# A change to a kernel

A Trainium2 kernel in raw Bass. Each change is traced through the code before it is run; then its result is given, and at the end why.

## The inputs

The reference program's inputs, by name, type and shape:

~~~text
x: float32 [3072, 128]
adj: float32 [3072, 3072]
L0_gnn_w_h: float32 [384, 128]
L0_gnn_w_hf: float32 [256, 128]
L0_gnn_wq: float32 [2, 128, 128]
L0_gnn_wk: float32 [2, 128, 128]
L0_gnn_wv: float32 [2, 128, 128]
L0_gnn_ffn_w: float32 [2, 128, 128]
L0_gnn_ffn_b: float32 [2, 128]
L1_gnn_W0: float32 [3, 128, 128]
L1_gnn_b0: float32 [128]
L1_gnn_W1: float32 [3, 128, 128]
L1_gnn_b1: float32 [128]
~~~

## The kernel

This version passes the check below. Parts that the changes do not touch are left out, as marked.

~~~python
from contextlib import ExitStack
import concourse.bass as bass
from concourse import mybir
P = 128
F32 = mybir.dt.float32
F32R = mybir.dt.float32r
BF16 = mybir.dt.bfloat16
U32 = mybir.dt.uint32
ALU = mybir.AluOpType
ACT = mybir.ActivationFunctionType
AX_X = mybir.AxisListType.X
N = 3072
TW = 512
TILES = N // TW
BLOCKS = N // P
BPT = TW // P
CH = 2
CW = CH * TW
CHUNKS = BLOCKS // CH
RAWS = 6
SPLITS = 4
HEADS = 2
DH = P // HEADS
LAYERS = 2
SLOTS = 3
BANKS = 8
TOP = 3
GATHERS = 10
POOL_MIXES = 18
CREDIT = 1
KB = 1024
def tile(t, shift=0):
    return bass.ds((t + shift) * TW, TW)
def cols(ap, n=P):
    return ap.rearrange("p (j k) -> p j k", k=n)
def gnn_kernel(nc, x_rows_d, x_cols_d, adj_t, w_h, w_hf, wq, wk, wv, ffn_w, ffn_b, cheb_w, cheb_b, out):
    with ExitStack() as ctx:
        def sb(name, width, dt=F32):
            return ctx.enter_context(nc.sbuf_tensor(name, [P, width], dt))
        def sem(name):
            return ctx.enter_context(nc.semaphore(name))
        def sems(name, n):
            return [sem(f"{name}{i}") for i in range(n)]
        ps = ctx.enter_context(nc.psum_tensor("ps", [P, BANKS * TW], F32))
        def bank(k):
            return ps[:, k * TW:(k + 1) * TW]
        plane_x = sb("plane_x", N)
        plane_y = sb("plane_y", N + TW)
        wh_s = sb("wh_s", 3 * P)
        whf_s = sb("whf_s", 2 * P)
        wq_s = sb("wq_s", LAYERS * P)
        wk_s = sb("wk_s", LAYERS * P)
        wv_s = sb("wv_s", LAYERS * P)
# ... lines 54 to 61 left out
        sum_stage = sb("sum_stage", TW)
        y_stage = sb("y_stage", TW)
        relu_stage = sb("relu_stage", TW)
        exp_stage = sb("exp_stage", TW)
        turn_stage = sb("turn_stage", TW)
# ... lines 67 to 70 left out
        squares = sb("squares", BLOCKS)
        inv_norm = sb("inv_norm", BLOCKS)
# ... lines 73 to 81 left out
        def at(name, kb, width, dt=F32):
            return nc.alloc_sbuf_tensor_at(name, [P, width], dt, offset=base + kb * KB)
        k_split = [[at(f"k_split{b}{h}", 36 * b + 12 * h, N, F32R) for h in range(HEADS)] for b in range(LAYERS)]
        v_rows = [at(f"v_rows{b}", 36 * b + 24, N) for b in range(LAYERS)]
# ... lines 86 to 94 left out
        y_rows = at("y_rows", 0, N)
        unit_hi, unit_lo = at("unit_hi", 12, N, F32R), at("unit_lo", 24, N, F32R)
# ... lines 97 to 107 left out
        y_dram = nc.dram_tensor("y_scratch", [N, P], F32)
# ... lines 109 to 117 left out
        agg_kept, gate_ready, gate_relu, gated = sem("agg_kept"), sem("gate_ready"), sem("gate_relu"), sem("gated")
        h2_ready, y0_kept, y0_cols = sem("h2_ready"), sem("y0_kept"), sem("y0_cols")
        kv_ready, k0_hi, k0_lo, v0_kept = sem("kv_ready"), sem("k0_hi"), sem("k0_lo"), sem("v0_kept")
        scores_ready, tanh_done, probs_used = sem("scores_ready"), sem("tanh_done"), sem("probs_used")
        att_kept = sem("att_kept")
        side_ready, side_done = sem("side_ready"), sem("side_done")
        relu_kept, k_hi_kept, q_hi_kept = sem("relu_kept"), sem("k_hi_kept"), sem("q_hi_kept")
        y_squared = sem("y_squared")
        y_out, x_again = sem("y_out"), sem("x_again")
        sum_eps, fl_kept = sem("sum_eps"), sem("fl_kept")
        unit_staged, unit_turned = sem("unit_staged"), sem("unit_turned")
        unit_hi_kept, unit_lo_kept = sem("unit_hi_kept"), sem("unit_lo_kept")
        block_staged, cos_ready, cos_kept = sem("block_staged"), sem("cos_ready"), sem("cos_kept")
        exp_done, top_done, index_done = sem("exp_done"), sem("top_done"), sem("index_done")
        gathered = sems("gathered", BLOCKS)
# ... lines 133 to 148 left out
            x1_turned: CREDIT, x1_cols: CREDIT, a_turned: CREDIT, a_cols_kept: CREDIT, a_lo_kept: CREDIT,
            h_staged: CREDIT, h_turned: CREDIT, h_lo_kept: CREDIT, out_free: CREDIT,
        }
        def job_f(b, tau):
            return 2 + 4 * tau if b == 0 else 27 + 3 * tau
        first_q = [0, 22]
        last_f0 = 23
        block = ctx.enter_context(nc.Block())
        def chunk_no(n_pass, t, c):
            return CHUNKS * TILES * n_pass + c + t * CHUNKS
        def split_no(n_pass, t, c):
            whole = n_pass > 1 or (n_pass == 1 and not (isinstance(t, int) and t == 0))
            return chunk_no(n_pass, t, c) - (CHUNKS if whole else 0)
        def tile_done(n_pass, tau):
            return SPLITS + CHUNKS * (TILES * n_pass + 1) + tau * CHUNKS
        def is_kept(n_pass, c):
            return n_pass > 0 and c == CHUNKS - 1
        def raw_chunk(n_pass, t, c):
            if is_kept(n_pass, c):
                return adj_kept[:, bass.ds(t * CW, CW)]
            return (raws_front if n_pass == 0 else raws_cheb)[c % RAWS][:, :]
        def loads_before(n_pass, c):
            last = CHUNKS - 1 - c % RAWS == CHUNKS - RAWS
            per_tile = CHUNKS // RAWS
            if n_pass == 0 or not last:
                return per_tile * TILES * n_pass + c // RAWS, per_tile
            return per_tile * TILES + (per_tile - 1) * TILES * (n_pass - 1), per_tile - 1
        def wait_chunk(engine, n_pass, t, c):
            before, per_tile = loads_before(n_pass, c)
            if not is_kept(n_pass, c):
                engine.wait_ge(adj_in[c % RAWS], 16 * (before + 1) + t * (16 * per_tile))
            elif n_pass == 1:
                engine.wait_ge(kept_in, 16 + t * 16)
        @block.sync
        def _(sp):
            def load(n_pass, t, c):
                if n_pass == 1 and isinstance(t, int) and RAWS <= t * CHUNKS + c < RAWS + CHUNKS:
                    sp.wait_ge(chunk_used, SPLITS + chunk_no(n_pass, t, c) - RAWS + 1)
                else:
                    sp.wait_ge(lo_kept, split_no(n_pass, t, c) + 1)
                sp.dma_start(raw_chunk(n_pass, t, c), adj_t[:, bass.ds(t * (BLOCKS * TW) + c * CW, CW)]).then_inc(
                    kept_in if is_kept(n_pass, c) else adj_in[c % RAWS], 16)
            sp.dma_start(wh_s[:, :], w_h).then_inc(loaded_first, 16)
            for t in range(TILES):
                sp.dma_start(plane_x[:, t * TW:(t + 1) * TW], x_cols_d[:, t * TW:(t + 1) * TW]).then_inc(x_in[t], 16)
            sp.dma_start(xh[:, :, 0:P], cols(x_rows_d)).then_inc(rows_in, 16)
            for n_pass in range(1 + 2 * LAYERS):
                if n_pass == 1:
                    sp.wait_ge(y_out, 16)
                    sp.wait_ge(unit_staged, TILES)
                if n_pass == 1:
                    for c in range(2 * CHUNKS):
                        if c == CHUNKS - 1:
                            sp.wait_ge(index_done, 2 + BLOCKS)
                            sp.wait_ge(exp_done, 2 + BLOCKS)
                        load(n_pass, c // CHUNKS, c % CHUNKS)
                with sp.Fori(2 if n_pass == 1 else 0, TILES) as t:
# ... lines 206 to 209 left out
        def _(pool):
# ... lines 211 to 215 left out
            pool.affine_select(out=ident[:, :], in_=ident[:, :], compare_op=ALU.not_equal, fill=1.0, base=0,
                               pattern=[[-1, P]], channel_multiplier=1).then_inc(ident_set, 1)
            pool.memset(plane_y[:, N:N + TW], 0.0).then_inc(consts_set, 1)
            def inv_root(dst, src, width):
                return pool.tensor_tensor(out=dst, in0=src, in1=half_power[:, 0:1].to_broadcast([P, width]),
                                          op=ALU.pow)
            pool.wait_ge(consts_set, 2)
            pool.wait_ge(uc_summed, BLOCKS // 2)
            inv_root(inv_norm[:, :], squares[:, :], BLOCKS).then_inc(norm_kept, 1)
            pool.wait_ge(side_done, job_f(1, TILES - 1) + 2)
            pool.dma_start(y_dram[:, :].rearrange("(j p) d -> p j d", p=P), cols(y_rows[:, :])).then_inc(y_out, 16)
            pool.wait_ge(sum_eps, 1)
            inv_root(inv_norm[:, :], squares[:, :], BLOCKS).then_inc(fl_kept, 1)
            mixes = 0
            pool.wait_ge(y_out, 16)
            for j in range(BLOCKS + 8):
                q = (j - 11) // BPT
                if (j - 11) % BPT == 0 and 0 <= q < TILES:
                    pool.wait_ge(ln_var, q + 1)
                    inv_root(inv_std[:, :], var_eps[:, :], BPT).then_inc(ln_power, 1)
                if j < BLOCKS:
                    pool.wait_ge(index_done, 2 + j + 1)
# ... lines 238 to 273 left out
        def _(act):
# ... lines 275 to 277 left out
            def copy(dst, src):
                return act.activation(dst, src, ACT.Copy)
# ... lines 280 to 294 left out
            def gate_relu_of(tau):
                act.wait_ge(gate_ready, 2 * tau + CREDIT + 1)
                act.wait_ge(y0_kept, CREDIT + tau)
                act.activation(relu_stage[:, :], ps[:, tile(tau)], ACT.Relu).then_inc(gate_relu, 1)
            def y0_of(tau):
                act.wait_ge(y0_kept, CREDIT + tau + 1)
                copy(plane_y[:, tile(tau)], y_stage[:, :]).then_inc(y0_cols, 1)
            def kv0_of(tau):
                act.wait_ge(kv_ready, 2 * tau + CREDIT + 1)
                for h in range(HEADS):
                    copy(k_split[0][h][0:DH, tile(tau)], bank(7)[h * DH:(h + 1) * DH, :]).then_inc(k0_hi, 1)
                act.wait_ge(kv_ready, 2 * tau + CREDIT + 2)
                copy(v_rows[0][:, tile(tau)], ps[:, tile(tau)]).then_inc(v0_kept, 1)
# ... lines 308 to 319 left out
                        y0_of(t - 1)
                    if c == 11:
                        kv0_of(t - 1)
            gate_relu_of(TILES - 1)
            y0_of(TILES - 1)
            kv0_of(TILES - 1)
            def relu_of(b, tau, job):
                act.wait_ge(side_ready, job + 1)
                act.activation(relu_stage[:, :], bank(7), ACT.Relu, bias=ffnb_s[:, b:b + 1]).then_inc(relu_kept, 1)
            def k_hi_of(tau, job):
                act.wait_ge(side_ready, job + 1)
                for h in range(HEADS):
                    copy(k_split[1][h][0:DH, tile(tau)], bank(7)[h * DH:(h + 1) * DH, :]).then_inc(k_hi_kept, 1)
            def q_hi_of(t, job):
                act.wait_ge(side_ready, job + 1)
                for h in range(HEADS):
                    for z in range(2):
                        copy(q_hi[h][z * DH:(z + 1) * DH, tile(t)],
                             bank(7)[h * DH:(h + 1) * DH, :]).then_inc(q_hi_kept, 1)
            def tanh_tile(b, t, after):
                for g in range(BLOCKS):
                    s = g % SLOTS
                    act.wait_ge(scores_ready, BLOCKS * (TILES * b + t) + g + 1)
                    act.wait_ge(probs_used, BLOCKS * (TILES * b + t) + g + 1)
                    act.activation(probs[s], ps[:, HEADS * s * TW:HEADS * (s + 1) * TW], ACT.Tanh).then_inc(
                        tanh_done, 1)
                    after(g)
            for b in range(LAYERS):
                q_hi_of(0, first_q[b])
                def first(g):
                    if b and g == 5:
                        relu_of(0, TILES - 1, last_f0)
                    if b and g == 9:
                        k_hi_of(TILES - 1, last_f0 + 1)
                    if g == 18:
                        q_hi_of(1, 1 if b == 0 else last_f0 + 3)
                tanh_tile(b, 0, first)
                with act.Fori(1, TILES) as t:
                    def later(g):
                        f = job_f(b, t - 1)
                        if g == 5:
                            relu_of(b, t - 1, f)
                        if b == 0 and g == 9:
                            k_hi_of(t - 1, f + 1)
                        if g == 18:
                            q_hi_of(t + 1, f + (3 if b == 0 else 2))
                    tanh_tile(b, t, later)
                if b == 0:
                    act.dma_start(plane_x[:, :], x_rows_d).then_inc(x_again, 16)
            relu_of(1, TILES - 1, job_f(1, TILES - 1))
            for t in range(TILES):
                act.wait_ge(unit_turned, t + 1)
                copy(unit_hi[:, t * TW:(t + 1) * TW], bank(t)).then_inc(unit_hi_kept, 1)
            def stage_block(j, i):
                for z, unit in enumerate((unit_hi, unit_lo)):
                    ins = copy(block_split[i][:, z * P:(z + 1) * P], unit[:, bass.ds(j * P, P)].bitcast(F32))
                ins.then_inc(block_staged, 1)
            def cos_block(q, i, last=False):
                for n in range(TILES):
                    u = TILES * i + n
# ... lines 380 to 390 left out
            def top_exp(q):
                act.wait_ge(top_done, BPT * q + BPT)
                act.activation(cols(weight_e[:, :], TOP)[:, bass.ds(BPT * q, BPT), :],
                               cols(top_v[:, :], 8)[:, bass.ds(BPT * q, BPT), 0:TOP], ACT.Exp).then_inc(weight_exp, 1)
            def diff_exp(q):
                act.wait_ge(weight_diff, q + 1)
                w = weight_e[:, bass.ds(q * (BPT * TOP), BPT * TOP)]
                act.activation(w, w, ACT.Exp).then_inc(weight_exp, 1)
            def cos_tile(q, last=False):
                for i in range(BPT):
                    cos_block(q, i, last)
                    if i == 0:
                        top_exp(q - 1)
                    if i == 1:
                        diff_exp(q - 1)
            act.wait_ge(unit_lo_kept, 1)
            stage_block(0, 0)
            stage_block(1, 1)
            for i in range(BPT):
# ... lines 410 to 415 left out
            def a_stage_of(b, tau):
                act.wait_ge(chunk_used, tile_done(1 + 2 * b, tau))
                act.wait_ge(a_turned, CREDIT + TILES * b + tau)
                act.wait_ge(a_cols_kept, CREDIT + TILES * b + tau)
                copy(sum_stage[:, :], ps[:, tile(tau)]).then_inc(a_staged, 1)
            def a_hi_of(b, tau):
                act.wait_ge(a_turned, CREDIT + TILES * b + tau + 1)
                copy(a_hi[:, tile(tau)], bank(6)).then_inc(a_hi_kept, 1)
            def pos_of(b, tau):
                act.wait_ge(chunk_used, tile_done(2 + 2 * b, tau))
                act.wait_ge(h_staged, CREDIT + TILES * b + tau)
                act.activation(relu_stage[:, :], ps[:, tile(tau)], ACT.Relu, bias=chebb_s[:, b:b + 1]).then_inc(pos_kept, 1)
            def exp_of(b, tau):
                act.wait_ge(neg_kept, TILES * b + tau + 1)
                act.activation(exp_stage[:, :], exp_stage[:, :], ACT.Exp).then_inc(exp_kept, 1)
            def h_hi_of(tau):
                act.wait_ge(h_turned, CREDIT + tau + 1)
                copy(z_hi[:, tile(tau)], bank(6)).then_inc(h_hi_kept, 1)
# ... lines 434 to 466 left out
        def _(pe):
            def adj_chunk(n_pass, t, c, zh, zl, his, los):
                pe.wait_ge(lo_kept, RAWS + split_no(n_pass, t, c) + 1)
                hi, lo = his[c % SPLITS], los[c % SPLITS]
                for i in range(CH):
                    j = c * CH + i
                    zj = slice(j * P, (j + 1) * P)
                    part = slice(i * TW, (i + 1) * TW)
                    dst = ps[:, tile(t)]
                    pe.matmul(dst, zh[:, zj], hi[:, part], start=(j == 0), stop=False)
                    pe.matmul(dst, zh[:, zj], lo[:, part], start=False, stop=False)
                    mm = pe.matmul(dst, zl[:, zj], hi[:, part], start=False, stop=(j == BLOCKS - 1))
                mm.then_inc(chunk_used, 1)
# ... lines 480 to 486 left out
            def turn(dst, src):
                for q in range(BPT):
                    mm = pe.transpose(dst[:, q * P:(q + 1) * P], src[:, q * P:(q + 1) * P], ident[:, :])
                return mm
# ... lines 491 to 513 left out
            def gate_of(tau):
                pe.wait_ge(agg_kept, tau + 1)
                pe.matmul(ps[:, tile(tau)], wh_s[:, P:2 * P], plane_x[:, tile(tau)], start=True, stop=False)
                pe.matmul(ps[:, tile(tau)], whf_s[:, 0:P], sum_stage[:, :], start=False, stop=True).then_inc(
                    gate_ready, 1)
                pe.wait_ge(k0_lo, 2 * tau + CREDIT)
                pe.matmul(bank(7), whf_s[:, P:2 * P], sum_stage[:, :], start=True, stop=True).then_inc(gate_ready, 1)
            def h2_of(tau):
                pe.wait_ge(gate_relu, tau + 1)
                pe.matmul(ps[:, tile(tau)], wh_s[:, 2 * P:3 * P], plane_x[:, tile(tau)], start=True,
                          stop=True).then_inc(h2_ready, 1)
            def kv0_of(tau):
                pe.wait_ge(y0_kept, CREDIT + tau + 1)
                pe.matmul(bank(7), wk_s[:, 0:P], y_stage[:, :], start=True, stop=True).then_inc(kv_ready, 1)
                for q in range(BPT):
                    mm = pe.matmul(ps[:, bass.ds(tau * TW + q * P, P)], y_stage[:, q * P:(q + 1) * P], wv_s[:, 0:P],
                                   start=True, stop=True)
                mm.then_inc(kv_ready, 1)
# ... lines 532 to 550 left out
                    if c == 9:
                        kv0_of(t - 1)
                    adj_chunk(0, t, c, *front)
            gate_of(TILES - 1)
            h2_of(TILES - 1)
            kv0_of(TILES - 1)
            def score(b, t, g):
                pe.wait_ge(tanh_done, BLOCKS * (TILES * b + t) + g + 1)
                for h in range(HEADS):
                    dst = bank(HEADS * (g % SLOTS) + h)
                    kb = k_split[b][h][:, g * P:(g + 1) * P]
                    pe.matmul(dst, kb, q_hi[h][:, tile(t)], start=True, stop=False)
                    mm = pe.matmul(dst, kb, q_lo[h][:, tile(t)], start=False, stop=True)
                mm.then_inc(scores_ready, 1)
            def weigh(b, t, g):
                pe.wait_ge(tanh_done, SLOTS + BLOCKS * (TILES * b + t) + g + 1)
                for h in range(HEADS):
                    mm = pe.matmul(bank(6)[h * DH:(h + 1) * DH, :],
                                   v_rows[b][:, g * P + h * DH:g * P + (h + 1) * DH],
                                   probs[g % SLOTS][:, h * TW:(h + 1) * TW],
                                   start=(g == 0), stop=(g == BLOCKS - 1))
                mm.then_inc(probs_used, 1)
            def feed(b, tau, job):
                pe.wait_ge(att_kept, CREDIT + TILES * b + tau + 1)
                pe.wait_ge(side_done, job)
                pe.matmul(bank(7), ffn_s[:, b * P:(b + 1) * P], sum_stage[:, :], start=True, stop=True).then_inc(
                    side_ready, 1)
            def keys(job):
                pe.wait_ge(side_done, job)
                pe.matmul(bank(7), wk_s[:, P:2 * P], y_stage[:, :], start=True, stop=True).then_inc(side_ready, 1)
            def values(job):
                pe.wait_ge(side_done, job)
                for q in range(BPT):
                    mm = pe.matmul(bank(7)[:, q * P:(q + 1) * P], y_stage[:, q * P:(q + 1) * P], wv_s[:, P:2 * P],
                                   start=True, stop=True)
                mm.then_inc(side_ready, 1)
            def queries(b, t, job):
                if not (isinstance(job, int) and job == 0):
                    pe.wait_ge(side_done, job)
                pe.matmul(bank(7), wq_s[:, b * P:(b + 1) * P], plane_y[:, tile(t)], start=True, stop=True).then_inc(
                    side_ready, 1)
            def y_to_rows(job):
                pe.wait_ge(side_done, job)
                turn(bank(7), y_stage).then_inc(side_ready, 1)
            pe.wait_ge(k0_lo, 2 * TILES + CREDIT)
            pe.wait_ge(v0_kept, TILES)
            pe.wait_ge(y0_cols, CREDIT + TILES)
            for b in range(LAYERS):
                queries(b, 0, first_q[b])
                pe.wait_ge(side_done, first_q[b] + 1)
                score(b, 0, 0)
                score(b, 0, 1)
                for g in range(BLOCKS):
                    if b and g == 2:
                        feed(0, TILES - 1, last_f0)
                    if b and g == 6:
                        keys(last_f0 + 1)
                    if b and g == 10:
                        values(last_f0 + 2)
                    if g == 15:
                        queries(b, 1, 1 if b == 0 else last_f0 + 3)
                    if g + 2 < BLOCKS:
                        if b and g + 2 == BLOCKS - BPT:
                            pe.wait_ge(side_done, last_f0 + 3)
                        score(b, 0, g + 2)
                    if g == 0:
                        pe.wait_ge(att_kept, CREDIT + TILES * b)
                    weigh(b, 0, g)
                with pe.Fori(1, TILES) as t:
                    f = job_f(b, t - 1)
                    pe.wait_ge(side_done, f)
                    score(b, t, 0)
                    score(b, t, 1)
                    for g in range(BLOCKS):
                        if g == 2:
                            feed(b, t - 1, f)
                        if g == 6 and b == 0:
                            keys(f + 1)
                        if g == 6 and b == 1:
                            y_to_rows(f + 1)
                        if g == 10 and b == 0:
                            values(f + 2)
                        if g == 15:
                            queries(b, t + 1, f + (3 if b == 0 else 2))
                        if g + 2 < BLOCKS:
                            score(b, t, g + 2)
                        if g == 0:
                            pe.wait_ge(att_kept, CREDIT + TILES * b + t)
                        weigh(b, t, g)
            feed(1, TILES - 1, job_f(1, TILES - 1))
            y_to_rows(job_f(1, TILES - 1) + 1)
            pe.wait_ge(tanh_done, SLOTS + LAYERS * TILES * BLOCKS)
            for t in range(TILES):
                pe.wait_ge(unit_staged, t + 1)
                turn(bank(t), (relu_stage, exp_stage)[t % 2]).then_inc(unit_turned, 1)
            pe.wait_ge(unit_lo_kept, TILES)
            with pe.Fori(0, TILES) as q:
                for i in range(BPT):
                    pe.wait_ge(block_staged, BPT * q + i + 1)
# ... lines 650 to 675 left out
            def turn_h(b, tau):
                pe.wait_ge(h_staged, CREDIT + TILES * b + tau + 1)
                pe.wait_ge(h_lo_kept, CREDIT + TILES * b + tau)
                turn(bank(6), turn_stage).then_inc(h_turned, 1)
# ... lines 680 to 715 left out
        def _(dve):
            def copy(dst, src):
                return dve.tensor_scalar(dst, src, 1.0, None, ALU.mult)
            def sub(dst, a, b):
                return dve.tensor_tensor(out=dst, in0=a, in1=b.bitcast(F32), op=ALU.subtract)
            def low_part(n_pass, t, c, his, los):
                dve.wait_ge(hi_kept, split_no(n_pass, t, c) + 1)
                sub(los[c % SPLITS][:, :], raw_chunk(n_pass, t, c), his[c % SPLITS][:, :]).then_inc(lo_kept, 1)
# ... lines 724 to 736 left out
            def agg_of(tau):
                dve.wait_ge(gate_ready, 2 * tau + CREDIT)
                dve.wait_ge(chunk_used, tile_done(0, tau))
                dve.tensor_tensor(out=sum_stage[:, :], in0=ps[:, tile(tau)], in1=plane_y[:, tile(tau)],
                                  op=ALU.add).then_inc(agg_kept, 1)
            def gate_of(tau):
                dve.wait_ge(gate_ready, 2 * tau + CREDIT + 2)
                dve.wait_ge(gate_relu, tau + 1)
                dve.tensor_tensor(out=relu_stage[:, :], in0=bank(7), in1=relu_stage[:, :], op=ALU.mult).then_inc(
                    gated, 1)
            def y0_of(tau):
                dve.wait_ge(h2_ready, tau + 1)
                dve.wait_ge(gated, tau + 1)
                dve.wait_ge(kv_ready, 2 * tau + CREDIT)
                dve.wait_ge(y0_cols, CREDIT + tau)
                dve.tensor_tensor(out=y_stage[:, :], in0=ps[:, tile(tau)], in1=relu_stage[:, :], op=ALU.add).then_inc(
                    y0_kept, 1)
            def k0_lo_of(tau):
                for h in range(HEADS):
                    dve.wait_ge(k0_hi, 2 * tau + h + 1)
                    k = k_split[0][h]
                    sub(k[DH:P, tile(tau)], bank(7)[h * DH:(h + 1) * DH, :], k[0:DH, tile(tau)]).then_inc(k0_lo, 1)
# ... lines 759 to 778 left out
                    if c == 11:
                        k0_lo_of(t - 1)
            agg_of(TILES - 1)
            gate_of(TILES - 1)
            y0_of(TILES - 1)
            k0_lo_of(TILES - 1)
            dve.wait_ge(loaded, 16 * 8)
            def att_of(b, tau):
                dve.wait_ge(probs_used, SLOTS + BLOCKS * (TILES * b + 1) + tau * BLOCKS)
                copy(sum_stage[:, :], bank(6)).then_inc(att_kept, 1)
            def y_of(b, tau):
                dve.wait_ge(relu_kept, TILES * b + tau + 1)
                dve.tensor_tensor(out=y_stage[:, :], in0=plane_y[:, tile(tau)], in1=relu_stage[:, :],
                                  op=ALU.add).then_inc(side_done, 1)
            def k_lo_of(tau):
                for h in range(HEADS):
                    dve.wait_ge(k_hi_kept, 2 * tau + h + 1)
                    k = k_split[1][h]
                    ins = sub(k[DH:P, tile(tau)], bank(7)[h * DH:(h + 1) * DH, :], k[0:DH, tile(tau)])
                ins.then_inc(side_done, 1)
            def v_of(tau, job):
                dve.wait_ge(side_ready, job + 1)
                copy(v_rows[1][:, tile(tau)], bank(7)).then_inc(side_done, 1)
            def q_lo_of(t, n):
                for h in range(HEADS):
                    dve.wait_ge(q_hi_kept, 4 * n + 2 * h + 2)
                    for z in range(2):
                        part = slice(z * DH, (z + 1) * DH)
                        ins = sub(q_lo[h][part, tile(t)], bank(7)[h * DH:(h + 1) * DH, :], q_hi[h][part, tile(t)])
                ins.then_inc(side_done, 1)
            def rows_of(tau, job):
                dve.wait_ge(side_ready, job + 1)
                copy(y_rows[:, tile(tau)], bank(7)).then_inc(side_done, 1)
                dve.wait_ge(side_done, job + 1)
                dve.tensor_tensor(out=exp_stage[:, :], in0=y_rows[:, tile(tau)], in1=y_rows[:, tile(tau)],
                                  op=ALU.mult).then_inc(y_squared, 1)
                dve.wait_ge(y_squared, 2 * tau + 1)
                dve.tensor_reduce(squares[:, bass.ds(BPT * tau, BPT)], cols(exp_stage[:, :]), AX_X,
                                  ALU.add).then_inc(y_squared, 1)
            for b in range(LAYERS):
                q_lo_of(0, 7 * b)
                if b:
                    att_of(0, TILES - 1)
                    y_of(0, TILES - 1)
                    dve.wait_ge(side_done, last_f0 + 1)
                    copy(plane_y[:, (TILES - 1) * TW:N], y_stage[:, :])
                    k_lo_of(TILES - 1)
                    v_of(TILES - 1, last_f0 + 2)
                q_lo_of(1, 7 * b + 1)
                with dve.Fori(1, TILES) as t:
                    f = job_f(b, t - 1)
                    att_of(b, t - 1)
                    y_of(b, t - 1)
                    if b == 0:
                        dve.wait_ge(side_done, f + 1)
                        copy(plane_y[:, tile(t, -1)], y_stage[:, :])
                        k_lo_of(t - 1)
                        v_of(t - 1, f + 2)
                    else:
                        rows_of(t - 1, f + 1)
                    q_lo_of(t + 1, 7 * b + t + 1)
            f = job_f(1, TILES - 1)
            att_of(1, TILES - 1)
            y_of(1, TILES - 1)
            rows_of(TILES - 1, f + 1)
            for b in range(LAYERS):
                w0, w2 = (cheb_s[:, (3 * b + k) * P:(3 * b + k + 1) * P] for k in (0, 2))
                dve.tensor_tensor(out=cheb_mix[:, 2 * b * P:(2 * b + 1) * P], in0=w0, in1=w2, op=ALU.subtract)
                ins = dve.tensor_scalar(cheb_mix[:, (2 * b + 1) * P:(2 * b + 2) * P], w2, 2.0, None, ALU.mult)
            ins.then_inc(weights_mixed, 1)
            dve.wait_ge(y_squared, 2 * TILES)
            dve.tensor_scalar(squares[:, :], squares[:, :], P * 1e-6, None, ALU.add).then_inc(sum_eps, 1)
            dve.wait_ge(fl_kept, 1)
            def unit_lo_of(t):
                dve.wait_ge(unit_hi_kept, t + 1)
                nodes = slice(t * TW, (t + 1) * TW)
                sub(unit_lo[:, nodes], bank(t), unit_hi[:, nodes]).then_inc(unit_lo_kept, 1)
            for t in range(TILES):
                if t >= 2:
                    dve.wait_ge(unit_turned, t - 1)
                scale = inv_norm[:, BPT * t:BPT * (t + 1)].unsqueeze(2).to_broadcast([P, BPT, P])
                dve.tensor_tensor(out=cols((relu_stage, exp_stage)[t % 2][:, :]), in0=cols(y_rows[:, t * TW:(t + 1) * TW]),
                                  in1=scale, op=ALU.mult).then_inc(unit_staged, 1)
                if t:
                    unit_lo_of(t - 1)
            unit_lo_of(TILES - 1)
            def per_block(ap, q, n):
                return ap[:, BPT * q:BPT * (q + 1)].unsqueeze(2).to_broadcast([P, BPT, n])
            def of_tile(ap, q):
                return cols(ap[:, :], TOP)[:, BPT * q:BPT * (q + 1), :]
# ... lines 869 to 905 left out
            def normal(dst, src, i):
                return dve.tensor_scalar(dst[:, i * P:(i + 1) * P], src[:, i * P:(i + 1) * P],
                                         mean_var[:, 2 * i:2 * i + 1], inv_std[:, i:i + 1], ALU.subtract, ALU.mult)
            def find_top(j):
                dve.wait_ge(cos_kept, BANKS + TILES * (j + 1))
                top = top_v[:, j * 8:(j + 1) * 8]
                dve.max(top, cos_rows[j % 2][:, :]).then_inc(top_done, 1)
                dve.wait_ge(top_done, j + 1)
                dve.max_index(top_i[:, j * 8:(j + 1) * 8], top, cos_rows[j % 2][:, :]).then_inc(index_done, 1)
# ... lines 915 to 938 left out
                def due(lag):
                    return (j - lag) % BPT == 0 and 0 <= (j - lag) // BPT < TILES
# ... lines 941 to 960 left out
            def a_cols_of(b, tau):
                dve.wait_ge(a_staged, TILES * b + tau + 1)
                copy(a_cols[:, tile(tau)], sum_stage[:, :]).then_inc(a_cols_kept, 1)
            def a_lo_of(b, tau):
                dve.wait_ge(a_hi_kept, TILES * b + tau + 1)
                sub(a_lo[:, tile(tau)], bank(6), a_hi[:, tile(tau)]).then_inc(a_lo_kept, 1)
            def neg_of(b, tau):
                dve.wait_ge(pos_kept, TILES * b + tau + 1)
                dve.tensor_scalar(exp_stage[:, :], ps[:, tile(tau)], chebb_s[:, b:b + 1], 0.0, ALU.add, ALU.min).then_inc(
                    neg_kept, 1)
# ... lines 971 to 978 left out
            def h_lo_of(tau):
                dve.wait_ge(h_hi_kept, tau + 1)
                sub(z_lo[:, tile(tau)], bank(6), z_hi[:, tile(tau)]).then_inc(h_lo_kept, 1)
# ... lines 982 to 987 left out
            def result(tau):
                dve.wait_ge(ln_power, TILES + 1 + tau)
                dve.wait_ge(out_free, CREDIT + tau)
                for i in range(BPT):
                    ins = normal(out_stage, sum_stage, i)
                ins.then_inc(row_out, 1)
# ... lines 994 to 1025 left out
def kernel(x, adj, L0_gnn_w_h, L0_gnn_w_hf, L0_gnn_wq, L0_gnn_wk, L0_gnn_wv, L0_gnn_ffn_w, L0_gnn_ffn_b,
# ... lines 1027 to 1030 left out
    def rows(a):
        a = np.asarray(a)
        return a.reshape(-1, P, a.shape[-1]).transpose(1, 0, 2).reshape(P, -1)
    def side(w):
        return np.asarray(w).transpose(2, 0, 1).reshape(P, -1)
# ... lines 1036 to 1053 left out
    args = [nc.dram_tensor(f"in_{k}", v.shape, F32, kind="ExternalInput").ap() for k, v in arrays.items()]
    out = nc.dram_tensor("out_rows", (P, N), F32, kind="ExternalOutput").ap()
# ... lines 1056 to 1060 left out
~~~

## The check

Each version is built for the chip and then run in the instruction-level simulator with its race detector on. The run must end, and the outputs must be finite and agree with the reference within bounds. A version can fail by a data race, a semaphore race, a deadlock, NaN or inf, wrong values, a read of memory that it has not written, or a refusal by the build. The simulator fills memory that was never written with NaN and refuses most reads of bytes that still belong to an earlier tile.

## Change 1, to the kernel above

~~~diff
--- before.py
+++ after.py
@@ -124,9 +124,7 @@
         relu_kept, k_hi_kept, q_hi_kept = sem("relu_kept"), sem("k_hi_kept"), sem("q_hi_kept")
         y_squared = sem("y_squared")
         y_out, x_again = sem("y_out"), sem("x_again")
-        sum_eps, fl_kept = sem("sum_eps"), sem("fl_kept")
-        unit_staged, unit_turned = sem("unit_staged"), sem("unit_turned")
-        unit_hi_kept, unit_lo_kept = sem("unit_hi_kept"), sem("unit_lo_kept")
+        fl_kept, unit_staged, unit_hi_kept = sem("fl_kept"), sem("unit_staged"), sem("unit_hi_kept")
         block_staged, cos_ready, cos_kept = sem("block_staged"), sem("cos_ready"), sem("cos_kept")
         exp_done, top_done, index_done = sem("exp_done"), sem("top_done"), sem("index_done")
         gathered = sems("gathered", BLOCKS)
@@ -149,10 +147,10 @@
             x1_turned: CREDIT, x1_cols: CREDIT, a_turned: CREDIT, a_cols_kept: CREDIT, a_lo_kept: CREDIT,
             h_staged: CREDIT, h_turned: CREDIT, h_lo_kept: CREDIT, out_free: CREDIT,
         }
+        first_q, last_tile, second_q = [0, 27], [1, 28], [6, 31]
         def job_f(b, tau):
-            return 2 + 4 * tau if b == 0 else 27 + 3 * tau
-        first_q = [0, 22]
-        last_f0 = 23
+            return [7, 32][b] + 4 * tau
+        last_side = job_f(1, TILES - 1) + 3
         block = ctx.enter_context(nc.Block())
         def chunk_no(n_pass, t, c):
             return CHUNKS * TILES * n_pass + c + t * CHUNKS
@@ -194,7 +192,11 @@
             sp.dma_start(xh[:, :, 0:P], cols(x_rows_d)).then_inc(rows_in, 16)
             for n_pass in range(1 + 2 * LAYERS):
                 if n_pass == 1:
-                    sp.wait_ge(y_out, 16)
+                    with sp.Fori(0, TILES) as t:
+                        sp.wait_ge(side_done, job_f(1, 0) + 2 + t * 4)
+                        sp.dma_start(y_dram[:, :].rearrange("(j p) d -> p j d", p=P)[:, bass.ds(t * BPT, BPT), :],
+                                     cols(y_rows[:, tile(t)])).then_inc(y_out, 16)
+                    sp.wait_ge(y_out, 16 * TILES)
                     sp.wait_ge(unit_staged, TILES)
                 if n_pass == 1:
                     for c in range(2 * CHUNKS):
@@ -222,12 +224,12 @@
             pool.wait_ge(consts_set, 2)
             pool.wait_ge(uc_summed, BLOCKS // 2)
             inv_root(inv_norm[:, :], squares[:, :], BLOCKS).then_inc(norm_kept, 1)
-            pool.wait_ge(side_done, job_f(1, TILES - 1) + 2)
-            pool.dma_start(y_dram[:, :].rearrange("(j p) d -> p j d", p=P), cols(y_rows[:, :])).then_inc(y_out, 16)
-            pool.wait_ge(sum_eps, 1)
-            inv_root(inv_norm[:, :], squares[:, :], BLOCKS).then_inc(fl_kept, 1)
+            with pool.Fori(0, TILES) as t:
+                pool.wait_ge(y_squared, 3 + 3 * t)
+                rows = bass.ds(t * BPT, BPT)
+                inv_root(inv_norm[:, rows], squares[:, rows], BPT).then_inc(fl_kept, 1)
             mixes = 0
-            pool.wait_ge(y_out, 16)
+            pool.wait_ge(y_out, 16 * TILES)
             for j in range(BLOCKS + 8):
                 q = (j - 11) // BPT
                 if (j - 11) % BPT == 0 and 0 <= q < TILES:
@@ -320,16 +322,20 @@
                         y0_of(t - 1)
                     if c == 11:
                         kv0_of(t - 1)
-            gate_relu_of(TILES - 1)
-            y0_of(TILES - 1)
-            kv0_of(TILES - 1)
             def relu_of(b, tau, job):
                 act.wait_ge(side_ready, job + 1)
                 act.activation(relu_stage[:, :], bank(7), ACT.Relu, bias=ffnb_s[:, b:b + 1]).then_inc(relu_kept, 1)
-            def k_hi_of(tau, job):
+            def last_gate_of(job):
+                act.wait_ge(side_ready, job + 1)
+                act.wait_ge(y0_kept, CREDIT + TILES - 1)
+                act.activation(relu_stage[:, :], bank(7), ACT.Relu).then_inc(side_done, 1)
+            def unit_hi_of(tau, job):
+                act.wait_ge(side_ready, job + 1)
+                copy(unit_hi[:, tile(tau)], bank(7)).then_inc(unit_hi_kept, 1)
+            def k_hi_of(b, tau, job):
                 act.wait_ge(side_ready, job + 1)
                 for h in range(HEADS):
-                    copy(k_split[1][h][0:DH, tile(tau)], bank(7)[h * DH:(h + 1) * DH, :]).then_inc(k_hi_kept, 1)
+                    copy(k_split[b][h][0:DH, tile(tau)], bank(7)[h * DH:(h + 1) * DH, :]).then_inc(k_hi_kept, 1)
             def q_hi_of(t, job):
                 act.wait_ge(side_ready, job + 1)
                 for h in range(HEADS):
@@ -347,12 +353,17 @@
             for b in range(LAYERS):
                 q_hi_of(0, first_q[b])
                 def first(g):
-                    if b and g == 5:
-                        relu_of(0, TILES - 1, last_f0)
-                    if b and g == 9:
-                        k_hi_of(TILES - 1, last_f0 + 1)
-                    if g == 18:
-                        q_hi_of(1, 1 if b == 0 else last_f0 + 3)
+                    f = last_tile[b]
+                    if b == 0 and g == 4:
+                        last_gate_of(f)
+                    if b == 0 and g == 13:
+                        k_hi_of(0, TILES - 1, f + 3)
+                    if b == 1 and g == 5:
+                        relu_of(0, TILES - 1, f)
+                    if b == 1 and g == 9:
+                        k_hi_of(1, TILES - 1, f + 1)
+                    if g == 19:
+                        q_hi_of(1, second_q[b])
                 tanh_tile(b, 0, first)
                 with act.Fori(1, TILES) as t:
                     def later(g):
@@ -360,16 +371,16 @@
                         if g == 5:
                             relu_of(b, t - 1, f)
                         if b == 0 and g == 9:
-                            k_hi_of(t - 1, f + 1)
-                        if g == 18:
-                            q_hi_of(t + 1, f + (3 if b == 0 else 2))
+                            k_hi_of(1, t - 1, f + 1)
+                        if b == 1 and g == 14:
+                            unit_hi_of(t - 1, f + 2)
+                        if g == 19:
+                            q_hi_of(t + 1, f + 3)
                     tanh_tile(b, t, later)
                 if b == 0:
                     act.dma_start(plane_x[:, :], x_rows_d).then_inc(x_again, 16)
             relu_of(1, TILES - 1, job_f(1, TILES - 1))
-            for t in range(TILES):
-                act.wait_ge(unit_turned, t + 1)
-                copy(unit_hi[:, t * TW:(t + 1) * TW], bank(t)).then_inc(unit_hi_kept, 1)
+            unit_hi_of(TILES - 1, job_f(1, TILES - 1) + 2)
             def stage_block(j, i):
                 for z, unit in enumerate((unit_hi, unit_lo)):
                     ins = copy(block_split[i][:, z * P:(z + 1) * P], unit[:, bass.ds(j * P, P)].bitcast(F32))
@@ -403,7 +414,7 @@
                         top_exp(q - 1)
                     if i == 1:
                         diff_exp(q - 1)
-            act.wait_ge(unit_lo_kept, 1)
+            act.wait_ge(side_done, last_side)
             stage_block(0, 0)
             stage_block(1, 1)
             for i in range(BPT):
@@ -551,9 +562,6 @@
                     if c == 9:
                         kv0_of(t - 1)
                     adj_chunk(0, t, c, *front)
-            gate_of(TILES - 1)
-            h2_of(TILES - 1)
-            kv0_of(TILES - 1)
             def score(b, t, g):
                 pe.wait_ge(tanh_done, BLOCKS * (TILES * b + t) + g + 1)
                 for h in range(HEADS):
@@ -575,13 +583,24 @@
                 pe.wait_ge(side_done, job)
                 pe.matmul(bank(7), ffn_s[:, b * P:(b + 1) * P], sum_stage[:, :], start=True, stop=True).then_inc(
                     side_ready, 1)
-            def keys(job):
+            def last_gate(job):
                 pe.wait_ge(side_done, job)
-                pe.matmul(bank(7), wk_s[:, P:2 * P], y_stage[:, :], start=True, stop=True).then_inc(side_ready, 1)
-            def values(job):
+                pe.matmul(bank(7), wh_s[:, P:2 * P], plane_x[:, N - TW:N], start=True, stop=False)
+                pe.matmul(bank(7), whf_s[:, 0:P], sum_stage[:, :], start=False, stop=True).then_inc(side_ready, 1)
+            def last_f1(job):
+                pe.wait_ge(side_done, job)
+                pe.matmul(bank(7), whf_s[:, P:2 * P], sum_stage[:, :], start=True, stop=True).then_inc(side_ready, 1)
+            def last_h2(job):
+                pe.wait_ge(side_done, job)
+                pe.matmul(bank(7), wh_s[:, 2 * P:3 * P], plane_x[:, N - TW:N], start=True, stop=True).then_inc(
+                    side_ready, 1)
+            def keys(b, job):
+                pe.wait_ge(side_done, job)
+                pe.matmul(bank(7), wk_s[:, b * P:(b + 1) * P], y_stage[:, :], start=True, stop=True).then_inc(side_ready, 1)
+            def values(b, job):
                 pe.wait_ge(side_done, job)
                 for q in range(BPT):
-                    mm = pe.matmul(bank(7)[:, q * P:(q + 1) * P], y_stage[:, q * P:(q + 1) * P], wv_s[:, P:2 * P],
+                    mm = pe.matmul(bank(7)[:, q * P:(q + 1) * P], y_stage[:, q * P:(q + 1) * P], wv_s[:, b * P:(b + 1) * P],
                                    start=True, stop=True)
                 mm.then_inc(side_ready, 1)
             def queries(b, t, job):
@@ -592,26 +611,44 @@
             def y_to_rows(job):
                 pe.wait_ge(side_done, job)
                 turn(bank(7), y_stage).then_inc(side_ready, 1)
-            pe.wait_ge(k0_lo, 2 * TILES + CREDIT)
-            pe.wait_ge(v0_kept, TILES)
-            pe.wait_ge(y0_cols, CREDIT + TILES)
+            def unit_to_columns(tau, job):
+                pe.wait_ge(unit_staged, tau + 1)
+                pe.wait_ge(side_done, job)
+                turn(bank(7), turn_stage).then_inc(side_ready, 1)
+            pe.wait_ge(agg_kept, TILES)
+            pe.wait_ge(k0_lo, 2 * (TILES - 1) + CREDIT)
+            pe.wait_ge(v0_kept, TILES - 1)
+            pe.wait_ge(y0_cols, CREDIT + TILES - 1)
             for b in range(LAYERS):
                 queries(b, 0, first_q[b])
                 pe.wait_ge(side_done, first_q[b] + 1)
                 score(b, 0, 0)
                 score(b, 0, 1)
                 for g in range(BLOCKS):
-                    if b and g == 2:
-                        feed(0, TILES - 1, last_f0)
-                    if b and g == 6:
-                        keys(last_f0 + 1)
-                    if b and g == 10:
-                        values(last_f0 + 2)
-                    if g == 15:
-                        queries(b, 1, 1 if b == 0 else last_f0 + 3)
+                    f = last_tile[b]
+                    if b == 0:
+                        if g == 1:
+                            last_gate(f)
+                        if g == 4:
+                            last_f1(f + 1)
+                        if g == 7:
+                            last_h2(f + 2)
+                        if g == 10:
+                            keys(0, f + 3)
+                        if g == 13:
+                            values(0, f + 4)
+                    else:
+                        if g == 2:
+                            feed(0, TILES - 1, f)
+                        if g == 6:
+                            keys(1, f + 1)
+                        if g == 10:
+                            values(1, f + 2)
+                    if g == 16:
+                        queries(b, 1, second_q[b])
                     if g + 2 < BLOCKS:
-                        if b and g + 2 == BLOCKS - BPT:
-                            pe.wait_ge(side_done, last_f0 + 3)
+                        if g + 2 == BLOCKS - BPT:
+                            pe.wait_ge(side_done, second_q[b])
                         score(b, 0, g + 2)
                     if g == 0:
                         pe.wait_ge(att_kept, CREDIT + TILES * b)
@@ -625,25 +662,25 @@
                         if g == 2:
                             feed(b, t - 1, f)
                         if g == 6 and b == 0:
-                            keys(f + 1)
+                            keys(1, f + 1)
                         if g == 6 and b == 1:
                             y_to_rows(f + 1)
                         if g == 10 and b == 0:
-                            values(f + 2)
-                        if g == 15:
-                            queries(b, t + 1, f + (3 if b == 0 else 2))
+                            values(1, f + 2)
+                        if g == 11 and b == 1:
+                            unit_to_columns(t - 1, f + 2)
+                        if g == 16:
+                            queries(b, t + 1, f + 3)
                         if g + 2 < BLOCKS:
                             score(b, t, g + 2)
                         if g == 0:
                             pe.wait_ge(att_kept, CREDIT + TILES * b + t)
                         weigh(b, t, g)
-            feed(1, TILES - 1, job_f(1, TILES - 1))
-            y_to_rows(job_f(1, TILES - 1) + 1)
-            pe.wait_ge(tanh_done, SLOTS + LAYERS * TILES * BLOCKS)
-            for t in range(TILES):
-                pe.wait_ge(unit_staged, t + 1)
-                turn(bank(t), (relu_stage, exp_stage)[t % 2]).then_inc(unit_turned, 1)
-            pe.wait_ge(unit_lo_kept, TILES)
+            f = job_f(1, TILES - 1)
+            feed(1, TILES - 1, f)
+            y_to_rows(f + 1)
+            unit_to_columns(TILES - 1, f + 2)
+            pe.wait_ge(side_done, last_side)
             with pe.Fori(0, TILES) as q:
                 for i in range(BPT):
                     pe.wait_ge(block_staged, BPT * q + i + 1)
@@ -779,9 +816,6 @@
                     if c == 11:
                         k0_lo_of(t - 1)
             agg_of(TILES - 1)
-            gate_of(TILES - 1)
-            y0_of(TILES - 1)
-            k0_lo_of(TILES - 1)
             dve.wait_ge(loaded, 16 * 8)
             def att_of(b, tau):
                 dve.wait_ge(probs_used, SLOTS + BLOCKS * (TILES * b + 1) + tau * BLOCKS)
@@ -790,15 +824,15 @@
                 dve.wait_ge(relu_kept, TILES * b + tau + 1)
                 dve.tensor_tensor(out=y_stage[:, :], in0=plane_y[:, tile(tau)], in1=relu_stage[:, :],
                                   op=ALU.add).then_inc(side_done, 1)
-            def k_lo_of(tau):
+            def k_lo_of(b, tau, n):
                 for h in range(HEADS):
-                    dve.wait_ge(k_hi_kept, 2 * tau + h + 1)
-                    k = k_split[1][h]
+                    dve.wait_ge(k_hi_kept, 2 * n + h + 1)
+                    k = k_split[b][h]
                     ins = sub(k[DH:P, tile(tau)], bank(7)[h * DH:(h + 1) * DH, :], k[0:DH, tile(tau)])
                 ins.then_inc(side_done, 1)
-            def v_of(tau, job):
+            def v_of(b, tau, job):
                 dve.wait_ge(side_ready, job + 1)
-                copy(v_rows[1][:, tile(tau)], bank(7)).then_inc(side_done, 1)
+                copy(v_rows[b][:, tile(tau)], bank(7)).then_inc(side_done, 1)
             def q_lo_of(t, n):
                 for h in range(HEADS):
                     dve.wait_ge(q_hi_kept, 4 * n + 2 * h + 2)
@@ -812,56 +846,67 @@
                 dve.wait_ge(side_done, job + 1)
                 dve.tensor_tensor(out=exp_stage[:, :], in0=y_rows[:, tile(tau)], in1=y_rows[:, tile(tau)],
                                   op=ALU.mult).then_inc(y_squared, 1)
-                dve.wait_ge(y_squared, 2 * tau + 1)
-                dve.tensor_reduce(squares[:, bass.ds(BPT * tau, BPT)], cols(exp_stage[:, :]), AX_X,
-                                  ALU.add).then_inc(y_squared, 1)
+                dve.wait_ge(y_squared, 3 * tau + 1)
+                sums = squares[:, bass.ds(BPT * tau, BPT)]
+                dve.tensor_reduce(sums, cols(exp_stage[:, :]), AX_X, ALU.add).then_inc(y_squared, 1)
+                dve.wait_ge(y_squared, 3 * tau + 2)
+                dve.tensor_scalar(sums, sums, P * 1e-6, None, ALU.add).then_inc(y_squared, 1)
+            def unit_of(tau, job):
+                dve.wait_ge(fl_kept, tau + 1)
+                scale = inv_norm[:, bass.ds(BPT * tau, BPT)].unsqueeze(2).to_broadcast([P, BPT, P])
+                dve.tensor_tensor(out=cols(turn_stage[:, :]), in0=cols(y_rows[:, tile(tau)]), in1=scale,
+                                  op=ALU.mult).then_inc(unit_staged, 1)
+                dve.wait_ge(unit_hi_kept, tau + 1)
+                sub(unit_lo[:, tile(tau)], bank(7), unit_hi[:, tile(tau)]).then_inc(side_done, 1)
+            def y_to_columns(tau, job):
+                dve.wait_ge(side_done, job + 1)
+                copy(plane_y[:, tile(tau)], y_stage[:, :])
             for b in range(LAYERS):
                 q_lo_of(0, 7 * b)
-                if b:
+                f = last_tile[b]
+                if b == 0:
+                    dve.wait_ge(side_ready, f + 2)
+                    dve.wait_ge(side_done, f + 1)
+                    dve.tensor_tensor(out=relu_stage[:, :], in0=bank(7), in1=relu_stage[:, :], op=ALU.mult).then_inc(
+                        side_done, 1)
+                    dve.wait_ge(side_ready, f + 3)
+                    dve.wait_ge(side_done, f + 2)
+                    dve.wait_ge(kv_ready, 2 * (TILES - 1) + CREDIT)
+                    dve.wait_ge(y0_cols, CREDIT + TILES - 1)
+                    dve.tensor_tensor(out=y_stage[:, :], in0=bank(7), in1=relu_stage[:, :], op=ALU.add).then_inc(
+                        side_done, 1)
+                    y_to_columns(TILES - 1, f + 2)
+                    k_lo_of(0, TILES - 1, 0)
+                    v_of(0, TILES - 1, f + 4)
+                else:
                     att_of(0, TILES - 1)
                     y_of(0, TILES - 1)
-                    dve.wait_ge(side_done, last_f0 + 1)
-                    copy(plane_y[:, (TILES - 1) * TW:N], y_stage[:, :])
-                    k_lo_of(TILES - 1)
-                    v_of(TILES - 1, last_f0 + 2)
+                    y_to_columns(TILES - 1, f)
+                    k_lo_of(1, TILES - 1, TILES)
+                    v_of(1, TILES - 1, f + 2)
                 q_lo_of(1, 7 * b + 1)
                 with dve.Fori(1, TILES) as t:
                     f = job_f(b, t - 1)
                     att_of(b, t - 1)
                     y_of(b, t - 1)
                     if b == 0:
-                        dve.wait_ge(side_done, f + 1)
-                        copy(plane_y[:, tile(t, -1)], y_stage[:, :])
-                        k_lo_of(t - 1)
-                        v_of(t - 1, f + 2)
+                        y_to_columns(t - 1, f)
+                        k_lo_of(1, t - 1, t)
+                        v_of(1, t - 1, f + 2)
                     else:
                         rows_of(t - 1, f + 1)
+                        unit_of(t - 1, f + 2)
                     q_lo_of(t + 1, 7 * b + t + 1)
             f = job_f(1, TILES - 1)
             att_of(1, TILES - 1)
             y_of(1, TILES - 1)
             rows_of(TILES - 1, f + 1)
+            unit_of(TILES - 1, f + 2)
             for b in range(LAYERS):
                 w0, w2 = (cheb_s[:, (3 * b + k) * P:(3 * b + k + 1) * P] for k in (0, 2))
                 dve.tensor_tensor(out=cheb_mix[:, 2 * b * P:(2 * b + 1) * P], in0=w0, in1=w2, op=ALU.subtract)
                 ins = dve.tensor_scalar(cheb_mix[:, (2 * b + 1) * P:(2 * b + 2) * P], w2, 2.0, None, ALU.mult)
             ins.then_inc(weights_mixed, 1)
-            dve.wait_ge(y_squared, 2 * TILES)
-            dve.tensor_scalar(squares[:, :], squares[:, :], P * 1e-6, None, ALU.add).then_inc(sum_eps, 1)
-            dve.wait_ge(fl_kept, 1)
-            def unit_lo_of(t):
-                dve.wait_ge(unit_hi_kept, t + 1)
-                nodes = slice(t * TW, (t + 1) * TW)
-                sub(unit_lo[:, nodes], bank(t), unit_hi[:, nodes]).then_inc(unit_lo_kept, 1)
-            for t in range(TILES):
-                if t >= 2:
-                    dve.wait_ge(unit_turned, t - 1)
-                scale = inv_norm[:, BPT * t:BPT * (t + 1)].unsqueeze(2).to_broadcast([P, BPT, P])
-                dve.tensor_tensor(out=cols((relu_stage, exp_stage)[t % 2][:, :]), in0=cols(y_rows[:, t * TW:(t + 1) * TW]),
-                                  in1=scale, op=ALU.mult).then_inc(unit_staged, 1)
-                if t:
-                    unit_lo_of(t - 1)
-            unit_lo_of(TILES - 1)
             def per_block(ap, q, n):
                 return ap[:, BPT * q:BPT * (q + 1)].unsqueeze(2).to_broadcast([P, BPT, n])
             def of_tile(ap, q):
~~~

### Trace

1. Hunks in order.
 - Semaphores: `sum_eps`, `unit_turned`, `unit_lo_kept` removed.
 - Job numbers: `first_q=[0,27]`, `last_tile=[1,28]`, `second_q=[6,31]`, `job_f=[7,32][b]+4*tau`, `last_side`.
 - sp: six y stores, one per tile, counted on `y_out`.
 - pool: `inv_root` per tile on `y_squared`; `y_out` wait of 96.
 - act: tile 5 of the gate, the layer-0 keys and the unit columns move into the attention loops; `k_hi_of` takes b.
 - pe: `last_gate`, `last_f1`, `last_h2`, `unit_to_columns` on bank 7; entry waits lowered; second queries at g==16.
 - dve: the same jobs, with `unit_of`, `y_to_columns` and per-tile sums; `turn_stage` replaces the relu/exp pair.

2. Does the job numbering close? Layer 0: queries 0, last_gate 1, last_f1 2, last_h2 3, keys 4, values 5, queries 6. Job n waits for `side_done` n and raises `side_ready` to n+1. The loop starts at 7 with four jobs per tile; t=5 takes 23..26. Layer 1: queries 27, feed 28, keys 29, values 30, queries 31, then 32..35 at t=1 and 48..51 at t=5. The tail is feed 52, rows 53, unit 54, so `last_side` = 52+3 = 55. Every number agrees.

3. `side_done` now gets increments from act (`last_gate_of`) and dve. Can a wait be met by the wrong one? The dve `q_lo_of` gives 1; pe waits for it before `last_gate`; act waits `side_ready` 2 and gives 2; dve does `wait_ge(side_done, f + 1)` = 2 before the multiply that gives 3. The increments form a chain, so value 2 has one source.

4. Arithmetic of tile 5. Bank 7 receives x·wh1 + agg·whf0, relu goes to `relu_stage`; bank 7 then receives agg·whf1, multiplied in place; then x·wh2 is added into `y_stage`. That is the removed `gate_of`/`h2_of`/`y0_of`. Act waits `y0_kept` CREDIT+5, so dve's read of `relu_stage` in `y0_of(4)` is over. The `y_stage` write waits `kv_ready` 2*5+CREDIT and `y0_cols` CREDIT+5, covering both readers of tile 4. `sum_stage` holds agg 5 because pe waits `agg_kept` TILES, and `att_of(0,0)` comes later on dve, after `side_ready` 4 has been seen.

5. Entry to attention with lower waits: are banks 0 to 5 free? Bank 5 was read by `agg_of(5)`, covered by `agg_kept`. Bank 4 was last read by the v0 copy of tile 4, covered by `v0_kept` 5. Bank 7 needs `k0_lo` 2*5+CREDIT, which is dve's last subtract of tile 4 and follows act's high copies. `queries(0,0)` reads `plane_y` tile 0, covered by `y0_cols`. Bank 6 in the front phase lies partly in left-out lines; nothing printed puts a late reader there.

6. Keys and values of tile 5 are blocks 20..23. Score 20 is issued at g=18 behind `wait_ge(side_done, second_q[b])`: 6 for layer 0 (job 5 finished) and 31 for layer 1 (job 30 finished). Both k halves and v have landed.

7. `k_hi_kept`: the layer-0 tile 5 gives 1..2 with n=0; loop t=1 uses n=1, waiting for 3 and 4; t=5 uses n=5; the layer-1 start uses n=TILES=6, the seventh pair. The counts match.

8. Deadlock in the layer-0 first tile? `last_f1` at pe g=4 needs act after tanh 4, which needs score 4 (issued at g=2) and weigh 1. `values` at g=13 needs `k_hi_of` after tanh 13: score 13 went out at g=11, weigh 10 at g=10. `queries` at g=16 needs only dve. `q_hi_of` after tanh 19 follows the queries. Layer 1: `values` at g=10 needs tanh 9, scored at g=7. No cycle.

9. Layer-1 loop: `unit_to_columns` at g=11 waits `unit_staged`, which needs rows (g=6), then pool's `fl_kept`, with no act work between. `unit_hi_of` follows tanh 14, whose score goes out at g=12 and whose probs slot needs weigh 11. `queries` at g=16 waits f+3, raised by the `unit_lo` subtract. Open order, no wait backwards.

10. `y_squared` has three increments per tile: 3*tau+1, +2, +3. Pool waits 3+3t; at t=5 that is 18, the last. The in-place add waits for the reduce, as the Trainium skill's VectorE page requires for a same-engine read after write. Pool writes `inv_norm` in columns 4t..4t+3 and dve waits `fl_kept` tau+1 before reading them.

11. `turn_stage` reuse: the next `unit_of` write follows dve's wait on `unit_hi_kept`, itself after pe's four transposes. Act reads bank 7 before dve does, so the two engines do not meet in that bank.

12. Do `unit_hi` and `unit_lo`, now written during layer 1, destroy live data? They lie at 12 and 24 KiB, over `k_split[0][1]` and `v_rows[0]`. Layer 1 reads `k_split[1]` and `v_rows[1]` at 36..72. Layer-0 readers ended before `att_of(0,5)`, which waits on all `probs_used`; the first write needs job 34. They are disjoint from the live buffers seen.

13. Stores: sp waits 34+4t, reached when `rows_of(t)` has copied y (job 33+4t); t=5 waits 54. Six DMAs share `y_out`, which the Trainium skill's DMA page makes dangerous for intermediate values; both printed waits ask for 96, the full total. Loads into `raws_cheb` then also wait `unit_staged` 6, which follows `att_of(1,5)`, so attention reads are over and y has been read.

14. `plane_y` tile 5: dve copies it after `agg_of(5)` read it, before `queries(0,5)`; the k_lo increment after the copy orders pe. The `plane_x` reload by act comes after act has seen `side_ready` 5, beyond `last_h2`.

15. Entry to the cosines: pe and act both wait 55. That implies all `unit_lo`, act's `relu_of(1,5)` behind the last tanh, and dve's read of bank 6. Banks 0..7 are free. Removed waits on `unit_lo_kept` and `unit_turned` have no printed use left; left-out cos_block cannot be checked.

16. Operands: the new matmuls write 512 fp32 columns of one bank; pool touches only SBUF; F32R `unit_hi` and `unit_lo` are written by the same kinds of instruction as before. No SBUF growth appears.

17. No fault was found. The riskiest new access is the early `unit_lo`/`unit_hi` write through shared bank 7, closed by `queries(b, t + 1, f + 3)` waiting on `side_done` and by dve's `unit_hi_kept` wait. The forecast is a pass; the remaining doubt rests on left-out front-phase lines.

Verdict before the run: it passes the check (chance of passing: 83 in 100).

### Result

The version passed the check.

## Why change 1 passed

A near version deadlocked:

~~~text
DeadlockException: Deadlock detected!
simulate(): machine quiescent with 20 timeline(s) still parked — deadlock:
  core 0 I-1987: parked on SemWait { wait: SyncWait { sync_type: semaphore, id: 150, ant_name: Some("side_done"), wait_mode: sem_ge_imm, wait_value: Some(56), wait_reg: None }, receive_overhead_ns: 8 }
  core 0 I-258: parked on SemWait { wait: SyncWait { sync_type: semaphore, id: 120, ant_name: Some("chunk_used"), wait_mode: sem_ge_imm, wait_value: Some(77), wait_reg: None }, receive_overhead_ns: 0 }
[cut]
~~~

From that version to this one:

~~~diff
--- before.py
+++ after.py
@@ -151,5 +151,5 @@
         def job_f(b, tau):
             return [7, 32][b] + 4 * tau
-        last_side = job_f(1, TILES)
+        last_side = job_f(1, TILES - 1) + 3
         block = ctx.enter_context(nc.Block())
         def chunk_no(n_pass, t, c):
~~~

The easiest place to break was the final count of `side_done`, because the tail has three jobs where a layer-1 loop trip has four. `job_f(1, TILES - 1)` is 32 + 20 = 52. After the loop dve runs `y_of`, `rows_of` and `unit_of`, each with one increment, and there is no further `q_lo_of`; the count ends at 55. `last_side = job_f(1, TILES - 1) + 3` is 55, so `act.wait_ge(side_done, last_side)` and `pe.wait_ge(side_done, last_side)` are both met by the last `unit_lo` subtract.

The near version had `last_side = job_f(1, TILES)`, which is 32 + 24 = 56, the number a fourth job would have given. Its message shows an instruction parked on `side_done` at 56, a value no increment reaches. The message does not say which engine I-1987 belongs to; by the code both act and pe wait there. The wait on `chunk_used` at 77 is likely a consequence: pe cannot go on to the later adjacency chunks.

The rule comes from the code and the message: a wait must not ask for more than the sum of all increments. Nothing in the message depends on the simulator alone; on a chip such a wait would also not end (not run).

The trace in hindsight. The forecast was right. Step 2 decided it: it counted feed 52, rows 53, unit 54 and `last_side` 55, the very value the near version missed by one; step 15 tied both engines to it. Step 13 is true but terse: "Loads into `raws_cheb` then also wait `unit_staged` 6, which follows `att_of(1,5)`, so attention reads are over" names dve's read of bank 6; yet that read waits for the last `probs_used`, so the conclusion stands and only the chain was left out. Steps 5 and 15 rested partly on left-out lines; the pass settles those doubts for the simulator.

To carry over. When a chain of jobs on one counting semaphore is renumbered, count the increments of the tail separately from the loop's, and compare the final wait with that sum, since a last trip that omits a job ends one short of the next trip's start.
